# Linear layer, ternary top-k feed-forward block and three layer normalisations

A Trainium2 kernel in raw Bass, and a series of changes to it. Each change is traced through the code, then its result is given.

The kernel walks 32 tiles of 128 tokens through a software pipeline in which each engine runs its own unrolled loop over the step `s`, and each stage handles a tile at a fixed lag from `s`. PE forms the first product in `u_ps`, the hidden scores in `z_ps` and the output product in one of three `o_ps` banks. ACT and Pool search a per-row threshold by repeated sign counts, and DVE evacuates the scores into six `z_sb` slots, picks the exact top-k threshold and masks. The masked tile is split into fp16 high and low parts in `hh`, which SP transposes for PE; `general` redoes the selection exactly when a row's threshold was not confirmed. Counting semaphores order the engines and guard slot reuse; inside `general`, drains order DVE's own steps.

## The inputs

The reference program's inputs, by name, type and shape:

~~~text
L0_attn_x: float32 [8, 512, 512]
L0_attn_W: float32 [512, 512]
L0_attn_target_W: float32 [512, 512]
L0_attn_delta_W: float32 [512, 512]
L0_ffn_W_syn: float32 [2048, 512]
L0_ffn_b_syn: float32 [2048]
L0_ffn_W_out: float32 [512, 2048]
L0_ffn_b_out: float32 [512]
L0_ffn_gamma: float32 [512]
L0_ffn_beta: float32 [512]
~~~

## The kernel

This version passes the check below.

~~~python
import concourse.bass as bass
from concourse import mybir
from contextlib import ExitStack
FP32 = mybir.dt.float32
FP16 = mybir.dt.float16
I32 = mybir.dt.int32
ALU = mybir.AluOpType
ACT = mybir.ActivationFunctionType
AX = mybir.AxisListType.X
P = 128
TOK, D, N = 4096, 512, 2048
TILES = TOK // P
PAIRS = TILES // 2
KD = D // P
KN = N // P
QB = 4
HALF = N // 2
NZ = 256
BANK = 512
TOPK = max(1, int(N * (1.0 - 0.9)))
LN_EPS = 1e-5
H_LIMIT = 16384.0
X_SCALE = 512.0
U_SCALE = X_SCALE * X_SCALE
VAR_EPS = LN_EPS * X_SCALE * X_SCALE
ROUNDS = 5
SPREAD = 1.2945
MIDDLE = TOPK - 4.5
SIGN_MID = 2 * MIDDLE - N
SLOPE = 0.9 / (2 * N * 0.1755)
DAMP = 0.4
GATE = 8.5
LOWEST = -3.0e38
EARLY, BETWEEN = 30, 8
L_SEL, L_MM3, L_LN2, L_OUT = 2, 3, 4, 4
A_X, A_LN1, A_MM1 = 1, 3, 3
LAST = TILES - 1 + L_OUT
ZS, XS, OS = 6, 8, 3
TAIL = 4
def live(t):
    return 0 <= t < TILES
def upto(t):
    return min(max(t + 1, 0), TILES)
def postln_kernel(nc, x, xT, wT, dwT, w_synT, b_syn, w_outT, b_out, gamma, beta, out):
    ctx = ExitStack()
    with ctx:
        def sb(name, shape, dt=FP32):
            return ctx.enter_context(nc.sbuf_tensor(name, shape, dt))
        def pb(name, shape, dt=FP32):
            return ctx.enter_context(nc.psum_tensor(name, shape, dt))
        def sem(name):
            return ctx.enter_context(nc.semaphore(name))
        def wait(eng, s, value):
            if value > 0:
                eng.wait_ge(s, value)
        t_syn = sb("t_syn", [P, KD, N], FP16)
        t_out = sb("t_out", [P, KN, D], FP16)
        weff = sb("weff", [P, KD, D])
        bias_z = sb("bias_z", [P, N])
        vecs = sb("vecs", [P, 3, D])
        bout_s, gamma_s, beta_s = vecs[:, 0, :], vecs[:, 1, :], vecs[:, 2, :]
        ones = sb("ones", [P, P])
        place = sb("place", [P, 8])
        cst = sb("cst", [P, 4])
        xT_sb = sb("xT_sb", [P, 2, KD, 2 * P])
        x1s = sb("x1s", [P, XS, D])
        x1b = sb("x1b", [P, 2, D])
        x1g = sb("x1g", [P, 2, D])
        xh = sb("xh", [P, 2, 2, D], FP16)
        xhT = sb("xhT", [P, 2, 2 * KD, P], FP16)
        z_sb = sb("z_sb", [P, ZS, N])
        w_sb = sb("w_sb", [P, N])
        hh = sb("hh", [P, 2, 2, N], FP16)
        hT = sb("hT", [P, 2, 2, KN, P], FP16)
        junk = sb("junk", [P, 2, N], FP16)
        junk_ln = sb("junk_ln", [P, 3, D], FP16)
        y_sb = sb("y_sb", [P, 2, D])
        sums = sb("sums", [P, 2, 2])
        nmean = sb("nmean", [P, 2, 2])
        ss = sb("ss", [P, 2, 3])
        var = sb("var", [P, 2, 3])
        rs = sb("rs", [P, 2, 3])
        b3 = sb("b3", [P, 2])
        t_col = sb("t_col", [P, 2, ROUNDS])
        base = sb("base", [P, 2])
        slope = sb("slope", [P, 2, ROUNDS])
        dev = sb("dev", [P, 2, ROUNDS])
        signs = sb("signs", [P, 2, ROUNDS])
        tmp = sb("tmp", [P, 4])
        start = sb("start", [P, 5])
        m8 = sb("m8", [P, 2, 8])
        pick = sb("pick", [P, 2, 8])
        thr = sb("thr", [P, 2])
        hit = sb("hit", [P, 2])
        ok = sb("ok", [P, 2])
        flag = sb("flag", [1, 1], I32)
        psyn = sb("psyn", [P, KD + 1])
        nsyn = sb("nsyn", [P, 1])
        pout = sb("pout", [P, KD])
        wsum = sb("wsum", [P, KD])
        wmean = sb("wmean", [P, KD])
        part = sb("part", [P, 3])
        part_out = sb("part_out", [P, 1])
        sc = sb("sc", [P, 20])
        b_in = sb("b_in", [P, KN])
        b_sq = sb("b_sq", [P, KN])
        z_ps = pb("z_ps", [P, 2, HALF])
        u_ps = pb("u_ps", [P, BANK])
        o_ps = [pb(f"o_ps{k}", [P, BANK]) for k in range(OS)]
        neg_syn = hT[:, 0, 0, :, :].rearrange("p k t -> p (k t)")
        neg_out = hT[:, 1, 1, :, :].rearrange("p k t -> p (k t)")
        side = [hT[:, j, 1 - j, 8 * k:8 * (k + 1), :].rearrange("p k t -> p (k t)") for j in range(2) for k in range(2)]
        syn_in = [z_sb[:, k, :] for k in range(KD)]
        out_in = [hh[:, k, :, :].rearrange("p h n -> p (h n)").bitcast(FP32) for k in range(2)] + \
                 [z_sb[:, KD + k, :] for k in range(2)]
        dw_in = w_sb[:, :].rearrange("p (k n) -> p k n", k=KD)
        ident = y_sb[:, 0, 0:P]
        x_loaded = [sem(f"x_loaded{j}") for j in range(2)]
        weff_loaded = [sem(f"weff_loaded{h}") for h in range(2)]
        syn_loaded = [sem(f"syn_loaded{k}") for k in range(KD)]
        out_loaded = [sem(f"out_loaded{k}") for k in range(KD)]
        vec_loaded = sem("vec_loaded")
        bsyn_loaded = sem("bsyn_loaded")
        b_loaded = sem("b_loaded")
        stored = [sem(f"stored{j}") for j in range(2)]
        pool_setup = sem("pool_setup")
        consts_made = sem("consts_made")
        weff_made = sem("weff_made")
        vecs_made = sem("vecs_made")
        abs_summed = sem("abs_summed")
        nnz_summed = sem("nnz_summed")
        part_summed = sem("part_summed")
        sums_ready = sem("sums_ready")
        scaled = sem("scaled")
        over = sem("over")
        t_syn_made = sem("t_syn_made")
        t_out_made = sem("t_out_made")
        setup_step = sem("setup_step")
        b_norm2 = sem("b_norm2")
        b_norm = sem("b_norm")
        sigma_var = sem("sigma_var")
        sigma_step = sem("sigma_step")
        u_ready = sem("u_ready")
        sq_done = [sem(f"sq_done{k}") for k in range(3)]
        r_mean = sem("r_mean")
        v_mean = sem("v_mean")
        ln_var = sem("ln_var")
        rs_ready = sem("rs_ready")
        b3_ready = sem("b3_ready")
        x1_ready = sem("x1_ready")
        x_hi = sem("x_hi")
        x_lo = sem("x_lo")
        xT_done = [sem(f"xT_done{j}") for j in range(2)]
        z_ready = sem("z_ready")
        z_evac = sem("z_evac")
        counted = sem("counted")
        t_first = sem("t_first")
        base_made = sem("base_made")
        t_second = sem("t_second")
        update_step = sem("update_step")
        updated = [sem(f"updated{r}") for r in (2, 3)]
        masked = sem("masked")
        max8_done = sem("max8_done")
        thr_made = sem("thr_made")
        selected = sem("selected")
        flag_ready = sem("flag_ready")
        flag_read = sem("flag_read")
        h_made = sem("h_made")
        h_hi = sem("h_hi")
        h_lo = sem("h_lo")
        hiT = [[sem(f"hiT{j}{i}") for i in range(j + 1)] for j in range(2)]
        loT = [[sem(f"loT{j}{i}") for i in range(j + 1)] for j in range(2)]
        x1b_made = sem("x1b_made")
        x1g_made = sem("x1g_made")
        m3_done = sem("m3_done")
        r_made = sem("r_made")
        centred = sem("centred")
        v_made = sem("v_made")
        y_ready = sem("y_ready")
        def ln_no(s):
            return s + A_LN1 + 1
        def count_no(t, r):
            s = t + (r == ROUNDS - 1)
            whole = 4 * upto(s - 1) + upto(s - 2)
            order = [0] * live(s) + [4] * live(s - 1) + [1, 2, 3] * live(s)
            if s == 1:
                order = [0, 1, 4, 2, 3]
            return whole + order.index(r) + 1
        def parts(t):
            return [slice(0, HALF), slice(HALF, N)] if t == TILES - 1 else [slice(0, N)]
        def chunks(cut):
            return slice(cut.start // P, cut.stop // P)
        def flag_at(t):
            if t < OS:
                return o_ps[t][0:1, 0:1]
            return z_ps[0:1, 1, 0:1]
        block = ctx.enter_context(nc.Block())
        @block.sync
        def _(sp):
            xT_v = xT.rearrange("(k p) t -> p k t", p=P)
            out_v = out.rearrange("(t p) d -> p t d", p=P)
            syn_v = w_synT.rearrange("(k p) n -> p k n", p=P)
            outw_v = w_outT.rearrange("(k p) d -> p k d", p=P)
            def load(pair):
                j = pair % 2
                wait(sp, u_ready, 2 * pair - 2)
                sp.dma_start(xT_sb[:, j, :, :], xT_v[:, :, pair * 2 * P:(pair + 1) * 2 * P]).then_inc(x_loaded[j], 16)
            def load_out(k):
                dst = out_in[k].rearrange("p (c d) -> p c d", d=D)
                sp.dma_start(dst, outw_v[:, QB * k:QB * (k + 1), :]).then_inc(out_loaded[k], 16)
            wT_v, dwT_v = (a.rearrange("(k p) n -> p k n", p=P) for a in (wT, dwT))
            for h in range(2):
                sp.dma_start(weff[:, 2 * h:2 * h + 2, :], wT_v[:, 2 * h:2 * h + 2, :]).then_inc(weff_loaded[h], 16)
                sp.dma_start(dw_in[:, 2 * h:2 * h + 2, :], dwT_v[:, 2 * h:2 * h + 2, :]).then_inc(weff_loaded[h], 16)
            load(0)
            sp.dma_start(b_in[:, :], b_syn.rearrange("(p a) -> p a", p=P)).then_inc(b_loaded, 16)
            for k in range(KD):
                sp.dma_start(syn_in[k], syn_v[:, k, :]).then_inc(syn_loaded[k], 16)
            def transpose_x(t):
                j = t % 2
                sp.wait_ge(x_hi, t + 1)
                sp.wait_ge(x_lo, t + 1)
                wait(sp, z_ready, 2 * t - 2)
                sp.dma_start_transpose(out=xhT[:, j, :, :], in_=xh[:, j, :, :].rearrange("p h d -> p (h d)"))\
                    .then_inc(xT_done[j], 16)
            def transpose_hi(t):
                j = t % 2
                for i, cut in enumerate(parts(t)):
                    sp.wait_ge(h_hi, t + 1 + i)
                    wait(sp, m3_done, t - 1)
                    sp.dma_start_transpose(out=hT[:, j, 0, chunks(cut), :], in_=hh[:, j, 0, cut]).then_inc(hiT[j][i], 16)
            def transpose_lo(t):
                j = t % 2
                for i, cut in enumerate(parts(t)):
                    sp.wait_ge(h_lo, t + 1 + i)
                    wait(sp, m3_done, t - 1)
                    sp.dma_start_transpose(out=hT[:, j, 1, chunks(cut), :], in_=hh[:, j, 1, cut]).then_inc(loT[j][i], 16)
            def store(t):
                j = t % 2
                sp.wait_ge(y_ready, t + 1)
                sp.dma_start(out_v[:, t:t + 1, :], y_sb[:, j:j + 1, :]).then_inc(stored[j], 16)
            transpose_x(0)
            sp.dma_start(bias_z[:, :], b_syn.rearrange("(a n) -> a n", a=1).broadcast_to([P, N]))\
                .then_inc(bsyn_loaded, 16)
            load(1)
            load_out(0)
            load_out(1)
            load_out(2)
            transpose_x(1)
            load_out(3)
            for k, src in enumerate((b_out, gamma, beta)):
                sp.dma_start(vecs[:, k, :], src.rearrange("(a n) -> a n", a=1).broadcast_to([P, D])).then_inc(vec_loaded, 16)
            load(2)
            for s in range(1, LAST + 2):
                if s % 2 and (s + 5) // 2 < PAIRS:
                    load((s + 5) // 2)
                if live(s + A_X):
                    transpose_x(s + A_X)
                if live(s - L_SEL):
                    transpose_hi(s - L_SEL)
                    transpose_lo(s - L_SEL)
                if live(s - 1 - L_OUT):
                    store(s - 1 - L_OUT)
            for j in range(2):
                sp.wait_ge(stored[j], 16 * (TILES // 2))
        @block.gpsimd
        def _(pool):
            g = nc.gpsimd
            made = 0
            for ap, value in ((ident, 0.0), (ones[:, :], 1.0), (cst[:, 0:3], -0.5), (cst[:, 3:4], 0.5),
                              (sums[:, :, :], 0.0), (ss[:, :, :], 0.0), (nmean[:, :, :], 0.0)):
                g.memset(ap, value).then_inc(pool_setup, 1)
                made += 1
            for k in range(8):
                g.memset(place[:, k:k + 1], float(N - 2 * (TOPK - 1 - k))).then_inc(pool_setup, 1)
                made += 1
            pool.wait_ge(pool_setup, made)
            g.affine_select(out=ident, in_=ident, compare_op=ALU.not_equal, fill=1.0, base=0,
                            pattern=[[-1, P]], channel_multiplier=1).then_inc(consts_made, 1)
            pool.wait_ge(consts_made, 1)
            def bias_norm():
                pool.wait_ge(b_norm2, 1)
                g.tensor_tensor(sc[:, 3:4], sc[:, 16:17], cst[:, 3:4], ALU.pow).then_inc(b_norm, 1)
            def sigma():
                pool.wait_ge(sigma_var, 1)
                g.tensor_tensor(start[:, 0:1], sc[:, 14:15], cst[:, 3:4], ALU.pow).then_inc(sigma_step, 1)
                pool.wait_ge(sigma_step, 1)
                g.tensor_scalar(start[:, 1:2], start[:, 0:1], SPREAD, sc[:, 17:18], ALU.mult, ALU.add).then_inc(sigma_step, 1)
                g.tensor_scalar(start[:, 2:3], start[:, 0:1], -SLOPE, None, ALU.mult).then_inc(sigma_step, 1)
                pool.wait_ge(sigma_step, 3)
                g.tensor_scalar(start[:, 3:4], start[:, 2:3], SIGN_MID, start[:, 1:2], ALU.mult, ALU.add).then_inc(sigma_step, 1)
                g.tensor_scalar(start[:, 4:5], start[:, 2:3], SIGN_MID, None, ALU.mult).then_inc(sigma_step, 1)
                pool.wait_ge(sigma_step, 5)
            def mean_r(t):
                pool.wait_ge(r_made, t + 1)
                wait(pool, sq_done[1], t - 1)
                g.tensor_scalar(nmean[:, 0, t % 2:t % 2 + 1], sums[:, 0, t % 2:t % 2 + 1], -1.0 / D, None, ALU.mult)\
                    .then_inc(r_mean, 1)
            def mean_v(t):
                pool.wait_ge(v_made, t + 1)
                wait(pool, sq_done[2], t - 1)
                g.tensor_scalar(nmean[:, 1, t % 2:t % 2 + 1], sums[:, 1, t % 2:t % 2 + 1], -1.0 / D, None, ALU.mult)\
                    .then_inc(v_mean, 1)
            def scales(s):
                j, a, l, e = s % 2, s + A_LN1, s - L_MM3, s - L_OUT
                wait(pool, sq_done[0], upto(a))
                wait(pool, sq_done[1], upto(l))
                wait(pool, sq_done[2], upto(e))
                g.tensor_scalar(var[:, j, :], ss[:, j, :], 1.0 / D, VAR_EPS, ALU.mult, ALU.add).then_inc(ln_var, 1)
                pool.wait_ge(ln_var, ln_no(s))
                g.tensor_tensor(rs[:, j, :], var[:, j, :], cst[:, 0:3], ALU.pow).then_inc(rs_ready, 1)
                if live(e):
                    pool.wait_ge(rs_ready, ln_no(s))
                    pool.wait_ge(v_mean, e + 1)
                    g.tensor_tensor(b3[:, j:j + 1], nmean[:, 1, e % 2:e % 2 + 1], rs[:, j, 2:3], ALU.mult).then_inc(b3_ready, 1)
            def add_bout(t):
                pool.wait_ge(x1_ready, t + 1)
                wait(pool, r_made, t - 1)
                g.tensor_tensor(x1b[:, t % 2, :], x1s[:, t % XS, :], bout_s, ALU.add).then_inc(x1b_made, 1)
            def add_beta(t):
                wait(pool, v_made, t - 1)
                g.tensor_tensor(x1g[:, t % 2, :], x1s[:, t % XS, :], beta_s, ALU.add).then_inc(x1g_made, 1)
            steps_made = [0]
            def step(ins):
                steps_made[0] += 1
                ins.then_inc(update_step, 1)
                return steps_made[0]
            def second_base(t):
                pool.wait_ge(t_first, t + 1)
                g.tensor_tensor(base[:, t % 2:t % 2 + 1], t_col[:, t % 2, 1:2], start[:, 4:5], ALU.add).then_inc(base_made, 1)
            def update(t, r):
                j = t % 2
                signed, new, old = signs[:, j, r:r + 1], dev[:, j, r:r + 1], dev[:, j, r - 1:r]
                before = slope[:, j, r - 1:r] if r > 2 else start[:, 2:3]
                q = [tmp[:, k:k + 1] for k in range(4)]
                if r == 2:
                    pool.wait_ge(counted, count_no(t, 1))
                    made_old = step(g.tensor_scalar(old, signs[:, j, r - 1:r], SIGN_MID, None, ALU.add))
                    pool.wait_ge(update_step, made_old)
                pool.wait_ge(counted, count_no(t, r))
                crossed = step(g.tensor_scalar(q[0], signed, SIGN_MID, old, ALU.add, ALU.mult))
                made_dev = step(g.tensor_scalar(new, signed, SIGN_MID, None, ALU.add))
                pool.wait_ge(update_step, crossed)
                damp = step(g.tensor_scalar(q[1], q[0], 0.0, -DAMP, ALU.is_lt, ALU.mult))
                move = new
                if r == ROUNDS - 2:
                    pool.wait_ge(update_step, made_dev)
                    squared = step(g.tensor_scalar(q[2], new, new, None, ALU.mult))
                pool.wait_ge(update_step, damp)
                damped = step(g.tensor_scalar(slope[:, j, r:r + 1], q[1], before, before, ALU.mult, ALU.add))
                if r == ROUNDS - 2:
                    pool.wait_ge(update_step, squared)
                    move = q[3]
                    far = step(g.tensor_scalar(move, q[2], GATE ** 2, new, ALU.is_gt, ALU.mult))
                    pool.wait_ge(update_step, far)
                    wait(pool, selected, t - 1)
                else:
                    pool.wait_ge(t_second, t + 1)
                    pool.wait_ge(update_step, damped)
                g.tensor_scalar(t_col[:, j, r + 1:r + 2], move, slope[:, j, r:r + 1], t_col[:, j, r:r + 1],
                                ALU.mult, ALU.add).then_inc(updated[r - 2], 1)
                pool.wait_ge(updated[r - 2], t + 1)
            scales(-3)
            scales(-2)
            bias_norm()
            sigma()
            scales(-1)
            for s in range(LAST + 1):
                l, e = s - L_MM3, s - L_OUT
                if s > TILES and live(l):
                    add_beta(l)
                if live(l):
                    mean_r(l)
                if live(s):
                    second_base(s)
                if live(l + 1):
                    if l + 1 == 0:
                        pool.wait_ge(vecs_made, 1)
                    add_bout(l + 1)
                if live(s + A_LN1) or live(l) or live(e):
                    scales(s)
                if s <= TILES and live(l):
                    add_beta(l)
                if live(s):
                    update(s, 2)
                if live(l):
                    mean_v(l)
                if live(s):
                    update(s, 3)
        @block.scalar
        def _(act):
            a_ = nc.scalar
            def sum_syn(k, i, n):
                act.wait_ge(syn_loaded[k], 16)
                wait(act, abs_summed, i - 1)
                a_.activation(junk[:, i % 2, 0:n], syn_in[k][:, 0:n], ACT.Abs, accum_out=psyn[:, k:k + 1]).then_inc(abs_summed, 1)
            def sign_syn(i):
                c, k = divmod(i, KD)
                act.wait_ge(scaled, 1)
                wait(act, t_syn_made, i - 3)
                a_.activation(side[i % 4], syn_in[k][:, c * HALF:(c + 1) * HALF], ACT.Sign, bias=sc[:, 2:3])\
                    .then_inc(over, 1)
            def sum_out(k):
                act.wait_ge(out_loaded[k], 16)
                act.wait_ge(nnz_summed, 1)
                act.wait_ge(abs_summed, 2 + k)
                a_.activation(junk[:, k % 2, :], out_in[k], ACT.Abs, accum_out=pout[:, k:k + 1]).then_inc(abs_summed, 1)
            def sum_nnz():
                act.wait_ge(t_syn_made, KD)
                act.wait_ge(abs_summed, 2)
                a_.activation(junk[:, 0, 0:KD * NZ].rearrange("p (k n) -> p k n", k=KD), t_syn[:, :, 0:NZ], ACT.Square,
                              accum_out=nsyn[:, :]).then_inc(nnz_summed, 1)
            def square1(s, t):
                act.wait_ge(u_ready, t + 1)
                wait(act, ln_var, ln_no(s - 2))
                wait(act, sq_done[0], t)
                a_.activation(junk_ln[:, 0, :], u_ps[:, :], ACT.Square, scale=1.0 / X_SCALE,
                              accum_out=ss[:, s % 2, 0:1]).then_inc(sq_done[0], 1)
            def square2(s, t):
                act.wait_ge(r_mean, t + 1)
                wait(act, ln_var, ln_no(s - 2))
                wait(act, sq_done[1], t)
                a_.activation(junk_ln[:, 1, :], o_ps[t % OS][:, :], ACT.Square, bias=nmean[:, 0, t % 2:t % 2 + 1],
                              accum_out=ss[:, s % 2, 1:2]).then_inc(sq_done[1], 1)
            def square3(s, t):
                act.wait_ge(v_mean, t + 1)
                wait(act, ln_var, ln_no(s - 2))
                wait(act, sq_done[2], t)
                a_.activation(junk_ln[:, 2, :], o_ps[t % OS][:, :], ACT.Square, bias=nmean[:, 1, t % 2:t % 2 + 1],
                              accum_out=ss[:, s % 2, 2:3]).then_inc(sq_done[2], 1)
            def count(t, r):
                j = t % 2
                if r == 0:
                    act.wait_ge(z_evac, 2 * t + 2)
                    act.wait_ge(sigma_step, 5)
                    act.wait_ge(nnz_summed, 1)
                    act.wait_ge(abs_summed, 4)
                    at = start[:, 1:2]
                else:
                    at = t_col[:, j, r:r + 1]
                    if r == 1:
                        act.wait_ge(t_first, t + 1)
                    elif r == 2:
                        act.wait_ge(t_second, t + 1)
                    else:
                        act.wait_ge(updated[r - 3], t + 1)
                    if r == ROUNDS - 1:
                        wait(act, selected, t - 1)
                n = count_no(t, r)
                wait(act, counted, n - 2)
                a_.activation(junk[:, n % 2, :], z_sb[:, t % ZS, :], ACT.Sign, bias=at, scale=-1.0,
                              accum_out=signs[:, j, r:r + 1]).then_inc(counted, 1)
            def first_step(t):
                act.wait_ge(counted, count_no(t, 0))
                a_.activation(t_col[:, t % 2, 1:2], signs[:, t % 2, 0:1], ACT.Identity,
                              bias=start[:, 3:4], scale=start[:, 2:3]).then_inc(t_first, 1)
            def second_step(t):
                act.wait_ge(counted, count_no(t, 1))
                act.wait_ge(base_made, t + 1)
                a_.activation(t_col[:, t % 2, 2:3], signs[:, t % 2, 1:2], ACT.Identity,
                              bias=base[:, t % 2:t % 2 + 1], scale=start[:, 2:3]).then_inc(t_second, 1)
            def ln1_out(s, t):
                act.wait_ge(rs_ready, ln_no(s))
                wait(act, x1g_made, t - XS + 1)
                a_.activation(x1s[:, t % XS, :], u_ps[:, :], ACT.Copy, scale=rs[:, s % 2, 0:1]).then_inc(x1_ready, 1)
            def hi_x(t):
                act.wait_ge(x1_ready, t + 1)
                wait(act, xT_done[t % 2], 16 * (t // 2))
                a_.activation(xh[:, t % 2, 0, :], x1s[:, t % XS, :], ACT.Copy).then_inc(x_hi, 1)
            def ln3_out(s, t):
                act.wait_ge(b3_ready, t + 1)
                wait(act, stored[t % 2], 16 * (t // 2))
                a_.activation(y_sb[:, t % 2, :], o_ps[t % OS][:, :], ACT.Identity, bias=b3[:, s % 2:s % 2 + 1],
                              scale=rs[:, s % 2, 2:3]).then_inc(y_ready, 1)
            def hi_h(t):
                wait(act, h_lo, t - 1)
                wait(act, hiT[t % 2][0], 16 * (t // 2))
                for i, cut in enumerate(parts(t)):
                    act.wait_ge(h_made, t + 1 + i)
                    a_.activation(hh[:, t % 2, 0, cut], z_sb[:, t % ZS, cut], ACT.Copy, scale=sc[:, 6:7]).then_inc(h_hi, 1)
            square1(-3, 0)
            ln1_out(-3, 0)
            hi_x(0)
            sum_syn(2, 0, N)
            sum_syn(3, 1, HALF)
            square1(-2, 1)
            sign_syn(0)
            sign_syn(1)
            sign_syn(2)
            ln1_out(-2, 1)
            hi_x(1)
            sign_syn(3)
            sign_syn(4)
            sum_nnz()
            for i in range(5, 8):
                sign_syn(i)
            sum_out(0)
            square1(-1, 2)
            sum_out(1)
            count(0, 0)
            first_step(0)
            ln1_out(-1, 2)
            hi_x(2)
            count(0, 1)
            second_step(0)
            square1(0, 3)
            count(0, 2)
            ln1_out(0, 3)
            count(0, 3)
            hi_x(3)
            for s in range(1, LAST + 1):
                l, e, a = s - L_MM3, s - L_OUT, s + A_LN1
                if live(s):
                    count(s, 0)
                if live(s):
                    first_step(s)
                if live(a):
                    square1(s, a)
                if s == TILES:
                    count(s - 1, 4)
                if live(l):
                    square2(s, l)
                if live(s - 1) and 1 < s < TILES:
                    count(s - 1, 4)
                if live(s):
                    count(s, 1)
                    second_step(s)
                if s == 1:
                    count(0, 4)
                if live(s):
                    count(s, 2)
                if live(a):
                    ln1_out(s, a)
                if live(s - 1):
                    hi_h(s - 1)
                if live(s):
                    count(s, 3)
                if live(a):
                    hi_x(a)
                if live(e):
                    ln3_out(s, e)
                if live(l):
                    square3(s + 1, l)
        @block.vector
        def _(dve):
            v = nc.vector
            nstep = [0]
            def link(ins):
                nstep[0] += 1
                ins.then_inc(setup_step, 1)
                dve.wait_ge(setup_step, nstep[0])
            def syn_weights(i):
                c, k = divmod(i, KD)
                below_lo = neg_syn[:, (i % 2) * HALF:(i % 2 + 1) * HALF]
                wait(dve, t_syn_made, i - 1)
                link(v.tensor_scalar(below_lo, syn_in[k][:, c * HALF:(c + 1) * HALF], sc[:, 2:3], -1.0, ALU.is_lt, ALU.mult))
                dve.wait_ge(over, i + 1)
                v.tensor_tensor(t_syn[:, k, c * HALF:(c + 1) * HALF], side[i % 4], below_lo, ALU.max).then_inc(t_syn_made, 1)
            def first_weights(h):
                ks = range(2 * h, 2 * h + 2)
                dve.wait_ge(weff_loaded[h], 32)
                for k in ks:
                    v.scalar_tensor_tensor(weff[:, k, :], weff[:, k, :], 1.0, dw_in[:, k, :], ALU.mult, ALU.add,
                                           accum_out=wsum[:, k:k + 1]).then_inc(setup_step, 1)
                nstep[0] += 2
                dve.wait_ge(setup_step, nstep[0])
                dve.wait_ge(consts_made, 1)
                for k in ks:
                    at = weff[:, k, k * P:(k + 1) * P]
                    v.tensor_tensor(at, at, ident, ALU.add).then_inc(setup_step, 1)
                nstep[0] += 2
                link(v.tensor_scalar(wmean[:, 2 * h:2 * h + 2], wsum[:, 2 * h:2 * h + 2], 1.0, -U_SCALE / D, ALU.add, ALU.mult))
                for k in ks:
                    v.tensor_scalar(weff[:, k, :], weff[:, k, :], U_SCALE, wmean[:, k:k + 1], ALU.mult, ALU.add)\
                        .then_inc(weff_made, 1)
            def sum_syn(k, n0, i):
                dve.wait_ge(syn_loaded[k], 16)
                src = syn_in[k][:, n0:N]
                link(v.scalar_tensor_tensor(w_sb[:, n0:N], src, -1.0, src, ALU.mult, ALU.max, accum_out=psyn[:, i:i + 1]))
            def first_sums():
                dve.wait_ge(b_loaded, 16)
                v.tensor_reduce(part[:, 1:2], b_in[:, :], AX, ALU.add).then_inc(setup_step, 1)
                nstep[0] += 1
                link(v.tensor_tensor(b_sq[:, :], b_in[:, :], b_in[:, :], ALU.mult))
                link(v.tensor_reduce(part[:, 2:3], b_sq[:, :], AX, ALU.add))
            def syn_scale():
                dve.wait_ge(abs_summed, 2)
                v.tensor_reduce(part[:, 0:1], psyn[:, :], AX, ALU.add).then_inc(part_summed, 1)
                dve.wait_ge(sums_ready, 1)
                link(v.tensor_scalar(sc[:, 0:1], o_ps[0][:, 0:1], 1.0 / (N * D), None, ALU.mult))
                link(v.tensor_scalar(sc[:, 1:2], sc[:, 0:1], 1e-8, 0.5, ALU.add, ALU.mult))
                v.tensor_scalar(sc[:, 2:3], sc[:, 1:2], -1.0, None, ALU.mult).then_inc(scaled, 1)
                dve.wait_ge(scaled, 1)
                v.tensor_copy(sc[:, 16:17], o_ps[0][:, 2:3]).then_inc(b_norm2, 1)
                link(v.tensor_scalar(sc[:, 17:18], o_ps[0][:, 1:2], 1.0 / N, None, ALU.mult))
            def scaling():
                dve.wait_ge(b_norm, 1)
                link(v.scalar_tensor_tensor(sc[:, 4:5], sc[:, 0:1], float(D), sc[:, 3:4], ALU.mult, ALU.add))
                link(v.tensor_scalar(sc[:, 4:5], sc[:, 4:5], 1e-20, None, ALU.max))
                link(v.tensor_scalar(sc[:, 5:6].bitcast(I32), sc[:, 4:5].bitcast(I32), 0x7F800000, None,
                                     ALU.bitwise_and))
                link(v.reciprocal(sc[:, 6:7], sc[:, 5:6]))
                link(v.tensor_scalar(sc[:, 6:7], sc[:, 6:7], H_LIMIT, None, ALU.mult))
            def spread():
                v.tensor_scalar(sc[:, 7:8], sc[:, 0:1], 1.0 / X_SCALE, None, ALU.mult).then_inc(setup_step, 1)
                v.tensor_scalar(sc[:, 12:13], sc[:, 16:17], 1.0 / N, None, ALU.mult).then_inc(setup_step, 1)
                v.tensor_scalar(sc[:, 13:14], sc[:, 17:18], sc[:, 17:18], None, ALU.mult).then_inc(setup_step, 1)
                v.tensor_scalar(sc[:, 15:16], sc[:, 0:1], sc[:, 0:1], 1.0 / NZ, ALU.mult, ALU.mult).then_inc(setup_step, 1)
                nstep[0] += 4
                dve.wait_ge(setup_step, nstep[0])
                link(v.tensor_tensor(sc[:, 12:13], sc[:, 12:13], sc[:, 13:14], ALU.subtract))
                link(v.tensor_scalar(sc[:, 12:13], sc[:, 12:13], 0.0, None, ALU.max))
            def spread_out():
                dve.wait_ge(sums_ready, 2)
                v.scalar_tensor_tensor(sc[:, 14:15], o_ps[1][:, 0:1], sc[:, 15:16], sc[:, 12:13], ALU.mult, ALU.add)\
                    .then_inc(sigma_var, 1)
            def sum_out(k):
                dve.wait_ge(out_loaded[k], 16)
                link(v.scalar_tensor_tensor(w_sb[:, :], out_in[k], -1.0, out_in[k], ALU.mult, ALU.max,
                                            accum_out=pout[:, k:k + 1]))
            def out_part():
                dve.wait_ge(abs_summed, 4)
                v.tensor_reduce(part_out[:, :], pout[:, :], AX, ALU.add).then_inc(part_summed, 1)
            def out_scale():
                dve.wait_ge(sums_ready, 3)
                link(v.tensor_scalar(sc[:, 8:9], o_ps[2][:, 0:1], 1.0 / (N * D), None, ALU.mult))
                link(v.tensor_scalar(sc[:, 9:10], sc[:, 8:9], 1e-8, 0.5, ALU.add, ALU.mult))
                link(v.tensor_scalar(sc[:, 10:11], sc[:, 9:10], -1.0, None, ALU.mult))
                link(v.tensor_scalar(sc[:, 11:12], sc[:, 5:6], sc[:, 8:9], X_SCALE / H_LIMIT, ALU.mult, ALU.mult))
            def out_weights(k):
                wait(dve, t_out_made, k)
                link(v.tensor_scalar(neg_out, out_in[k], sc[:, 10:11], None, ALU.is_lt))
                v.scalar_tensor_tensor(t_out[:, QB * k:QB * (k + 1), :].rearrange("p c d -> p (c d)"), out_in[k],
                                       sc[:, 9:10], neg_out, ALU.is_gt, ALU.subtract).then_inc(t_out_made, 1)
            def scale_vecs():
                dve.wait_ge(vec_loaded, 48)
                v.tensor_scalar(vecs[:, :, :], vecs[:, :, :], X_SCALE, None, ALU.mult).then_inc(vecs_made, 1)
            def lo_h(t):
                j = t % 2
                wait(dve, loT[j][0], 16 * (t // 2))
                for i, cut in enumerate(parts(t)):
                    dve.wait_ge(h_hi, t + 1 + i)
                    v.scalar_tensor_tensor(hh[:, j, 1, cut], z_sb[:, t % ZS, cut], sc[:, 6:7], hh[:, j, 0, cut], ALU.mult,
                                           ALU.subtract).then_inc(h_lo, 1)
            def below(t):
                dve.wait_ge(updated[-1], t + 1)
                wait(dve, max8_done, t)
                z = z_sb[:, t % ZS, :]
                v.scalar_tensor_tensor(w_sb[:, :], z, t_col[:, t % 2, ROUNDS - 1:ROUNDS], z, ALU.is_le, ALU.mult)\
                    .then_inc(masked, 1)
            def top8(t):
                dve.wait_ge(masked, t + 1)
                v.max(out=m8[:, t % 2, :], in_=w_sb[:, :]).then_inc(max8_done, 1)
            def select(t):
                j = t % 2
                said = signs[:, j, ROUNDS - 1:ROUNDS]
                dve.wait_ge(max8_done, t + 1)
                dve.wait_ge(counted, count_no(t, 4))
                v.tensor_scalar(pick[:, j, :], place[:, :], said, None, ALU.is_equal, ALU.add,
                                accum_out=hit[:, j:j + 1]).then_inc(thr_made, 1)
                dve.wait_ge(thr_made, 2 * t + 1)
                v.scalar_tensor_tensor(ok[:, j:j + 1], m8[:, j, 0:1], t_col[:, j, ROUNDS - 1:ROUNDS], hit[:, j:j + 1],
                                       ALU.is_lt, ALU.mult).then_inc(selected, 1)
                v.scalar_tensor_tensor(pick[:, j, :], place[:, :], said, m8[:, j, :],
                                       ALU.is_equal, ALU.mult, accum_out=thr[:, j:j + 1]).then_inc(thr_made, 1)
            def evac(t, c):
                dve.wait_ge(z_ready, 2 * t + c + 1)
                if t == 0:
                    dve.wait_ge(bsyn_loaded, 16)
                if c == 0:
                    wait(dve, h_lo, t - ZS + 1)
                if t == KD:
                    dve.wait_ge(t_out_made, KD)
                v.scalar_tensor_tensor(z_sb[:, t % ZS, c * HALF:(c + 1) * HALF], z_ps[:, c, :], sc[:, 7:8],
                                       bias_z[:, c * HALF:(c + 1) * HALF], ALU.mult, ALU.add).then_inc(z_evac, 1)
            def lo_x(t):
                j = t % 2
                dve.wait_ge(x_hi, t + 1)
                wait(dve, xT_done[j], 16 * (t // 2))
                v.tensor_tensor(xh[:, j, 1, :], x1s[:, t % XS, :], xh[:, j, 0, :], ALU.subtract).then_inc(x_lo, 1)
            def general(t):
                j = t % 2
                dve.wait_ge(flag_ready, t + 1)
                v.tensor_copy(flag[:, :], flag_at(t)).then_inc(flag_read, 1)
                dve.wait_ge(flag_read, t + 1)
                good = dve.value_load(flag[0:1, 0:1], min_val=0, max_val=P)
                with dve.If(good != P):
                    v.tensor_copy(w_sb[:, :], z_sb[:, t % ZS, :])
                    dve.drain()
                    full, last = divmod(TOPK - 1, 8)
                    with dve.Fori(0, full):
                        v.max(out=m8[:, j, :], in_=w_sb[:, :])
                        dve.drain()
                        v.match_replace(out=w_sb[:, :], in_to_replace=m8[:, j, :], in_values=w_sb[:, :],
                                        imm_value=LOWEST)
                        dve.drain()
                    v.max(out=m8[:, j, :], in_=w_sb[:, :])
                    dve.drain()
                    v.tensor_scalar(thr[:, j:j + 1], m8[:, j, last:last + 1], 0.0, None, ALU.max)
                    dve.drain()
            def hidden(t):
                dve.wait_ge(thr_made, 2 * t + 2)
                for cut in parts(t):
                    z = z_sb[:, t % ZS, cut]
                    v.scalar_tensor_tensor(z, z, thr[:, t % 2:t % 2 + 1], z, ALU.is_ge, ALU.mult).then_inc(h_made, 1)
            def centre(s, t):
                dve.wait_ge(rs_ready, ln_no(s - 1))
                if t == 0:
                    dve.wait_ge(vecs_made, 1)
                v.scalar_tensor_tensor(o_ps[t % OS][:, :], o_ps[t % OS][:, :], nmean[:, 0, t % 2:t % 2 + 1], gamma_s,
                                       ALU.add, ALU.mult).then_inc(centred, 1)
            def add_v(s, t):
                dve.wait_ge(centred, t + 1)
                dve.wait_ge(x1g_made, t + 1)
                wait(dve, v_mean, t - 1)
                v.scalar_tensor_tensor(o_ps[t % OS][:, :], o_ps[t % OS][:, :], rs[:, (s - 1) % 2, 1:2], x1g[:, t % 2, :],
                                       ALU.mult, ALU.add, accum_out=sums[:, 1, t % 2:t % 2 + 1]).then_inc(v_made, 1)
            def add_r(t):
                dve.wait_ge(m3_done, t + 1)
                dve.wait_ge(x1b_made, t + 1)
                wait(dve, r_mean, t - 1)
                v.scalar_tensor_tensor(o_ps[t % OS][:, :], o_ps[t % OS][:, :], sc[:, 11:12], x1b[:, t % 2, :],
                                       ALU.mult, ALU.add, accum_out=sums[:, 0, t % 2:t % 2 + 1]).then_inc(r_made, 1)
            first_weights(0)
            first_weights(1)
            first_sums()
            sum_syn(0, 0, 0)
            lo_x(0)
            sum_syn(1, 0, 1)
            sum_syn(3, HALF, KD)
            syn_scale()
            for i in range(3):
                syn_weights(i)
            spread()
            syn_weights(3)
            lo_x(1)
            for i in range(4, 7):
                syn_weights(i)
            spread_out()
            evac(0, 0)
            syn_weights(7)
            evac(0, 1)
            scaling()
            sum_out(2)
            evac(1, 0)
            sum_out(3)
            out_part()
            lo_x(2)
            evac(1, 1)
            out_scale()
            out_weights(0)
            below(0)
            top8(0)
            out_weights(1)
            select(0)
            lo_x(3)
            evac(2, 0)
            general(0)
            hidden(0)
            scale_vecs()
            evac(2, 1)
            out_weights(2)
            lo_h(0)
            out_weights(3)
            for s in range(3, LAST + 1):
                f, l, d, a = s - L_SEL, s - L_MM3, s - L_LN2, s + A_X
                if s == 3:
                    evac(s, 0)
                if live(f):
                    below(f)
                    top8(f)
                if live(a):
                    lo_x(a)
                if live(f):
                    select(f)
                if live(d):
                    centre(s, d)
                if live(f):
                    general(f)
                    hidden(f)
                if live(d):
                    add_v(s, d)
                if live(s) and s > 3:
                    evac(s, 0)
                if live(f):
                    lo_h(f)
                if live(s):
                    evac(s, 1)
                if live(l):
                    add_r(l)
        @block.tensor
        def _(pe):
            mm = nc.tensor.matmul
            def mm1(t):
                j = (t // 2) % 2
                pe.wait_ge(x_loaded[j], 16 * (t // 4 + 1))
                wait(pe, x1_ready, t)
                for k in range(KD):
                    if t == 0:
                        pe.wait_ge(weff_made, k + 1)
                    last = mm(u_ps[:, :], xT_sb[:, j, k, (t % 2) * P:(t % 2 + 1) * P], weff[:, k, :],
                              start=k == 0, stop=k == KD - 1)
                last.then_inc(u_ready, 1)
            def mm2(t, c):
                j = t % 2
                if c == 0:
                    pe.wait_ge(xT_done[j], 16 * (t // 2 + 1))
                if c == 1 and OS <= t - L_SEL:
                    pe.wait_ge(flag_read, t - L_SEL + 1)
                wait(pe, z_evac, 2 * t + c - 1)
                for k in range(KD):
                    if t == 0:
                        pe.wait_ge(t_syn_made, c * KD + k + 1)
                    for h in range(2):
                        for b in range(HALF // BANK):
                            n0 = c * HALF + b * BANK
                            last = mm(z_ps[:, c, b * BANK:(b + 1) * BANK], xhT[:, j, h * KD + k, :],
                                      t_syn[:, k, n0:n0 + BANK], start=k == 0 and h == 0,
                                      stop=k == KD - 1 and h == 1)
                last.then_inc(z_ready, 1)
            def mm3_hi(t):
                j = t % 2
                wait(pe, y_ready, t - OS + 1)
                if t < OS:
                    pe.wait_ge(flag_read, t + 1)
                for i, cut in enumerate(parts(t)):
                    pe.wait_ge(hiT[j][i], 16 if i else 16 * (t // 2 + 1))
                    for c in range(cut.start // P, cut.stop // P):
                        mm(o_ps[t % OS][:, :], hT[:, j, 0, c, :], t_out[:, c, :], start=c == 0, stop=False)
            def mm3_lo(t):
                j = t % 2
                for i, cut in enumerate(parts(t)):
                    pe.wait_ge(loT[j][i], 16 if i else 16 * (t // 2 + 1))
                    for c in range(cut.start // P, cut.stop // P):
                        last = mm(o_ps[t % OS][:, :], hT[:, j, 1, c, :], t_out[:, c, :], start=False, stop=c == KN - 1)
                last.then_inc(m3_done, 1)
            def flags(t):
                pe.wait_ge(selected, t + 1)
                wait(pe, flag_read, t)
                if t >= OS:
                    pe.wait_ge(z_evac, 2 * upto(t + 1))
                mm(flag_at(t), ones[:, 0:1], ok[:, t % 2:t % 2 + 1], start=True, stop=True).then_inc(flag_ready, 1)
            def total(dst, src, made, count):
                pe.wait_ge(made, count)
                mm(dst, ones[:, :], src, start=True, stop=True).then_inc(sums_ready, 1)
            def keep_busy(n):
                for _ in range(n):
                    mm(z_ps[:, 1, BANK:BANK + P], ones[:, :], ones[:, :], start=True, stop=True)
            pe.wait_ge(consts_made, 1)
            keep_busy(EARLY)
            mm1(0)
            keep_busy(BETWEEN)
            mm1(1)
            keep_busy(BETWEEN)
            total(o_ps[0][:, 0:3], part[:, :], part_summed, 1)
            keep_busy(BETWEEN)
            mm2(0, 0)
            total(o_ps[1][:, 0:1], nsyn[:, :], nnz_summed, 1)
            mm1(2)
            mm2(0, 1)
            mm2(1, 0)
            mm1(3)
            mm2(1, 1)
            total(o_ps[2][:, 0:1], part_out[:, :], part_summed, 2)
            mm1(4)
            for s in range(2, LAST + 1):
                f, l = s - L_SEL, s - L_MM3
                if live(s):
                    mm2(s, 0)
                if live(s) and not OS <= f:
                    mm2(s, 1)
                if live(l):
                    if l == 0:
                        pe.wait_ge(t_out_made, KD)
                    mm3_hi(l)
                if live(f):
                    flags(f)
                if live(l):
                    mm3_lo(l)
                if live(s) and OS <= f:
                    mm2(s, 1)
                if live(s + A_MM1):
                    mm1(s + A_MM1)
_INS = ["x", "xT", "wT", "dwT", "w_synT", "b_syn", "w_outT", "b_out", "gamma", "beta"]
def kernel(L0_attn_x, L0_attn_W, L0_attn_target_W, L0_attn_delta_W, L0_ffn_W_syn, L0_ffn_b_syn, L0_ffn_W_out,
           L0_ffn_b_out, L0_ffn_gamma, L0_ffn_beta):
    import numpy as np
    import concourse.bacc as bacc
    from concourse.bass_utils import run_bass_kernel_spmd
    x = np.asarray(L0_attn_x)
    shape = x.shape
    x = x.reshape(TOK, D)
    host = {"x": x, "xT": x.T, "wT": np.asarray(L0_attn_W).T, "dwT": np.asarray(L0_attn_delta_W).T,
            "w_synT": np.asarray(L0_ffn_W_syn).T, "b_syn": np.asarray(L0_ffn_b_syn),
            "w_outT": np.asarray(L0_ffn_W_out).T, "b_out": np.asarray(L0_ffn_b_out),
            "gamma": np.asarray(L0_ffn_gamma), "beta": np.asarray(L0_ffn_beta)}
    nc = bacc.Bacc("TRN2", target_bir_lowering=False, num_devices=1)
    arrays, args = {}, []
    for name in _INS:
        a = np.ascontiguousarray(host[name])
        arrays[f"in_{name}"] = a
        args.append(nc.dram_tensor(f"in_{name}", a.shape, mybir.dt.from_np(a.dtype), kind="ExternalInput").ap())
    args.append(nc.dram_tensor("out_y", (TOK, D), FP32, kind="ExternalOutput").ap())
    postln_kernel(nc, *args)
    r = run_bass_kernel_spmd(nc, [arrays], core_ids=[0])
    return r.results[0]["out_y"].reshape(shape)
~~~

## The check

Each version is built for the chip and then run in the instruction-level simulator with its race detector on. The run must end, and the outputs must be finite and agree with the reference within bounds. A version can fail by a data race (a PSUM bank conflict among them), a semaphore race, a deadlock, NaN or inf, wrong values, a read of memory that it has not written, or a refusal by the build. The simulator fills memory that was never written with NaN and refuses most reads of bytes that still belong to an earlier tile.

## Change 1, to the kernel above

This one passes the check and is taken as given; some later changes start from it.

~~~diff
--- before.py
+++ after.py
@@ -166,6 +166,7 @@
         flag_ready = sem("flag_ready")
         flag_read = sem("flag_read")
         h_made = sem("h_made")
+        h_checked = sem("h_checked")
         h_hi = sem("h_hi")
         h_lo = sem("h_lo")
         hiT = [[sem(f"hiT{j}{i}") for i in range(j + 1)] for j in range(2)]
@@ -225,6 +226,7 @@
                     .then_inc(xT_done[j], 16)
             def transpose_hi(t):
                 j = t % 2
+                sp.wait_ge(h_checked, t + 1)
                 for i, cut in enumerate(parts(t)):
                     sp.wait_ge(h_hi, t + 1 + i)
                     wait(sp, m3_done, t - 1)
@@ -477,7 +479,7 @@
                 wait(act, hiT[t % 2][0], 16 * (t // 2))
                 for i, cut in enumerate(parts(t)):
                     act.wait_ge(h_made, t + 1 + i)
-                    a_.activation(hh[:, t % 2, 0, cut], z_sb[:, t % ZS, cut], ACT.Copy, scale=sc[:, 6:7]).then_inc(h_hi, 1)
+                    a_.activation(hh[:, t % 2, 0, cut], w_sb[:, cut], ACT.Copy, scale=sc[:, 6:7]).then_inc(h_hi, 1)
             square1(-3, 0)
             ln1_out(-3, 0)
             hi_x(0)
@@ -640,11 +642,12 @@
                 wait(dve, loT[j][0], 16 * (t // 2))
                 for i, cut in enumerate(parts(t)):
                     dve.wait_ge(h_hi, t + 1 + i)
-                    v.scalar_tensor_tensor(hh[:, j, 1, cut], z_sb[:, t % ZS, cut], sc[:, 6:7], hh[:, j, 0, cut], ALU.mult,
+                    v.scalar_tensor_tensor(hh[:, j, 1, cut], w_sb[:, cut], sc[:, 6:7], hh[:, j, 0, cut], ALU.mult,
                                            ALU.subtract).then_inc(h_lo, 1)
             def below(t):
                 dve.wait_ge(updated[-1], t + 1)
                 wait(dve, max8_done, t)
+                wait(dve, h_lo, t)
                 z = z_sb[:, t % ZS, :]
                 v.scalar_tensor_tensor(w_sb[:, :], z, t_col[:, t % 2, ROUNDS - 1:ROUNDS], z, ALU.is_le, ALU.mult)\
                     .then_inc(masked, 1)
@@ -668,7 +671,7 @@
                 if t == 0:
                     dve.wait_ge(bsyn_loaded, 16)
                 if c == 0:
-                    wait(dve, h_lo, t - ZS + 1)
+                    wait(dve, h_made, t - ZS + 1)
                 if t == KD:
                     dve.wait_ge(t_out_made, KD)
                 v.scalar_tensor_tensor(z_sb[:, t % ZS, c * HALF:(c + 1) * HALF], z_ps[:, c, :], sc[:, 7:8],
@@ -678,14 +681,22 @@
                 dve.wait_ge(x_hi, t + 1)
                 wait(dve, xT_done[j], 16 * (t // 2))
                 v.tensor_tensor(xh[:, j, 1, :], x1s[:, t % XS, :], xh[:, j, 0, :], ALU.subtract).then_inc(x_lo, 1)
+            def hidden(t):
+                dve.wait_ge(thr_made, 2 * t + 2)
+                for cut in parts(t):
+                    z = z_sb[:, t % ZS, cut]
+                    v.scalar_tensor_tensor(w_sb[:, cut], z, thr[:, t % 2:t % 2 + 1], z, ALU.is_ge, ALU.mult).then_inc(h_made, 1)
             def general(t):
                 j = t % 2
+                z = z_sb[:, t % ZS, :]
                 dve.wait_ge(flag_ready, t + 1)
                 v.tensor_copy(flag[:, :], flag_at(t)).then_inc(flag_read, 1)
                 dve.wait_ge(flag_read, t + 1)
                 good = dve.value_load(flag[0:1, 0:1], min_val=0, max_val=P)
                 with dve.If(good != P):
-                    v.tensor_copy(w_sb[:, :], z_sb[:, t % ZS, :])
+                    dve.wait_ge(h_hi, t + len(parts(t)))
+                    dve.drain()
+                    v.tensor_copy(w_sb[:, :], z)
                     dve.drain()
                     full, last = divmod(TOPK - 1, 8)
                     with dve.Fori(0, full):
@@ -698,11 +709,11 @@
                     dve.drain()
                     v.tensor_scalar(thr[:, j:j + 1], m8[:, j, last:last + 1], 0.0, None, ALU.max)
                     dve.drain()
-            def hidden(t):
-                dve.wait_ge(thr_made, 2 * t + 2)
-                for cut in parts(t):
-                    z = z_sb[:, t % ZS, cut]
-                    v.scalar_tensor_tensor(z, z, thr[:, t % 2:t % 2 + 1], z, ALU.is_ge, ALU.mult).then_inc(h_made, 1)
+                    v.scalar_tensor_tensor(w_sb[:, :], z, thr[:, j:j + 1], z, ALU.is_ge, ALU.mult)
+                    dve.drain()
+                    v.tensor_scalar(hh[:, j, 0, :], w_sb[:, :], sc[:, 6:7], None, ALU.mult)
+                    dve.drain()
+                dve.sem_inc(h_checked, 1)
             def centre(s, t):
                 dve.wait_ge(rs_ready, ln_no(s - 1))
                 if t == 0:
@@ -755,8 +766,8 @@
             select(0)
             lo_x(3)
             evac(2, 0)
+            hidden(0)
             general(0)
-            hidden(0)
             scale_vecs()
             evac(2, 1)
             out_weights(2)
@@ -776,8 +787,8 @@
                 if live(d):
                     centre(s, d)
                 if live(f):
+                    hidden(f)
                     general(f)
-                    hidden(f)
                 if live(d):
                     add_v(s, d)
                 if live(s) and s > 3:
~~~

## Change 2, on top of change 1

This one passes the check and is taken as given; a later change starts from it.

~~~diff
--- before.py
+++ after.py
@@ -23,6 +23,7 @@
 X_SCALE = 512.0
 U_SCALE = X_SCALE * X_SCALE
 VAR_EPS = LN_EPS * X_SCALE * X_SCALE
+SS_SCALE = 1.0 / D ** 3
 ROUNDS = 5
 SPREAD = 1.2945
 MIDDLE = TOPK - 4.5
@@ -32,6 +33,7 @@
 GATE = 8.5
 LOWEST = -3.0e38
 EARLY, BETWEEN = 30, 8
+LATE = {31: 8, 32: 18}
 L_SEL, L_MM3, L_LN2, L_OUT = 2, 3, 4, 4
 A_X, A_LN1, A_MM1 = 1, 3, 3
 LAST = TILES - 1 + L_OUT
@@ -295,12 +297,12 @@
                 pool.wait_ge(sigma_step, 5)
             def mean_r(t):
                 pool.wait_ge(r_made, t + 1)
-                wait(pool, sq_done[1], t - 1)
+                wait(pool, centred, t - 1)
                 g.tensor_scalar(nmean[:, 0, t % 2:t % 2 + 1], sums[:, 0, t % 2:t % 2 + 1], -1.0 / D, None, ALU.mult)\
                     .then_inc(r_mean, 1)
             def mean_v(t):
                 pool.wait_ge(v_made, t + 1)
-                wait(pool, sq_done[2], t - 1)
+                wait(pool, b3_ready, t - 1)
                 g.tensor_scalar(nmean[:, 1, t % 2:t % 2 + 1], sums[:, 1, t % 2:t % 2 + 1], -1.0 / D, None, ALU.mult)\
                     .then_inc(v_mean, 1)
             def scales(s):
@@ -514,14 +516,14 @@
                 l, e, a = s - L_MM3, s - L_OUT, s + A_LN1
                 if live(s):
                     count(s, 0)
-                if live(s):
-                    first_step(s)
-                if live(a):
-                    square1(s, a)
                 if s == TILES:
                     count(s - 1, 4)
                 if live(l):
                     square2(s, l)
+                if live(a):
+                    square1(s, a)
+                if live(s):
+                    first_step(s)
                 if live(s - 1) and 1 < s < TILES:
                     count(s - 1, 4)
                 if live(s):
@@ -533,16 +535,18 @@
                     count(s, 2)
                 if live(a):
                     ln1_out(s, a)
+                if s == TILES:
+                    ln3_out(s, e)
                 if live(s - 1):
                     hi_h(s - 1)
                 if live(s):
                     count(s, 3)
                 if live(a):
                     hi_x(a)
-                if live(e):
-                    ln3_out(s, e)
                 if live(l):
                     square3(s + 1, l)
+                if live(e) and s != TILES:
+                    ln3_out(s, e)
         @block.vector
         def _(dve):
             v = nc.vector
@@ -683,9 +687,11 @@
                 v.tensor_tensor(xh[:, j, 1, :], x1s[:, t % XS, :], xh[:, j, 0, :], ALU.subtract).then_inc(x_lo, 1)
             def hidden(t):
                 dve.wait_ge(thr_made, 2 * t + 2)
-                for cut in parts(t):
+                for i, cut in enumerate(parts(t)):
                     z = z_sb[:, t % ZS, cut]
                     v.scalar_tensor_tensor(w_sb[:, cut], z, thr[:, t % 2:t % 2 + 1], z, ALU.is_ge, ALU.mult).then_inc(h_made, 1)
+                    if i == 0:
+                        general(t)
             def general(t):
                 j = t % 2
                 z = z_sb[:, t % ZS, :]
@@ -694,7 +700,7 @@
                 dve.wait_ge(flag_read, t + 1)
                 good = dve.value_load(flag[0:1, 0:1], min_val=0, max_val=P)
                 with dve.If(good != P):
-                    dve.wait_ge(h_hi, t + len(parts(t)))
+                    dve.wait_ge(h_hi, t + 1)
                     dve.drain()
                     v.tensor_copy(w_sb[:, :], z)
                     dve.drain()
@@ -714,22 +720,26 @@
                     v.tensor_scalar(hh[:, j, 0, :], w_sb[:, :], sc[:, 6:7], None, ALU.mult)
                     dve.drain()
                 dve.sem_inc(h_checked, 1)
-            def centre(s, t):
-                dve.wait_ge(rs_ready, ln_no(s - 1))
+            def centre(t):
+                dve.wait_ge(r_mean, t + 1)
+                dve.wait_ge(sq_done[1], t + 1)
                 if t == 0:
                     dve.wait_ge(vecs_made, 1)
                 v.scalar_tensor_tensor(o_ps[t % OS][:, :], o_ps[t % OS][:, :], nmean[:, 0, t % 2:t % 2 + 1], gamma_s,
                                        ALU.add, ALU.mult).then_inc(centred, 1)
             def add_v(s, t):
                 dve.wait_ge(centred, t + 1)
+                dve.wait_ge(rs_ready, ln_no(s - 1))
                 dve.wait_ge(x1g_made, t + 1)
                 wait(dve, v_mean, t - 1)
+                wait(dve, sq_done[2], t - 1)
                 v.scalar_tensor_tensor(o_ps[t % OS][:, :], o_ps[t % OS][:, :], rs[:, (s - 1) % 2, 1:2], x1g[:, t % 2, :],
                                        ALU.mult, ALU.add, accum_out=sums[:, 1, t % 2:t % 2 + 1]).then_inc(v_made, 1)
             def add_r(t):
                 dve.wait_ge(m3_done, t + 1)
                 dve.wait_ge(x1b_made, t + 1)
                 wait(dve, r_mean, t - 1)
+                wait(dve, sq_done[1], t - 1)
                 v.scalar_tensor_tensor(o_ps[t % OS][:, :], o_ps[t % OS][:, :], sc[:, 11:12], x1b[:, t % 2, :],
                                        ALU.mult, ALU.add, accum_out=sums[:, 0, t % 2:t % 2 + 1]).then_inc(r_made, 1)
             first_weights(0)
@@ -767,7 +777,6 @@
             lo_x(3)
             evac(2, 0)
             hidden(0)
-            general(0)
             scale_vecs()
             evac(2, 1)
             out_weights(2)
@@ -784,11 +793,12 @@
                     lo_x(a)
                 if live(f):
                     select(f)
-                if live(d):
-                    centre(s, d)
+                if live(d) and f != TILES - 1:
+                    centre(d)
                 if live(f):
                     hidden(f)
-                    general(f)
+                if f == TILES - 1:
+                    centre(d)
                 if live(d):
                     add_v(s, d)
                 if live(s) and s > 3:
@@ -854,9 +864,9 @@
             def total(dst, src, made, count):
                 pe.wait_ge(made, count)
                 mm(dst, ones[:, :], src, start=True, stop=True).then_inc(sums_ready, 1)
-            def keep_busy(n):
+            def keep_busy(n, bank=z_ps[:, 1, BANK:BANK + P]):
                 for _ in range(n):
-                    mm(z_ps[:, 1, BANK:BANK + P], ones[:, :], ones[:, :], start=True, stop=True)
+                    mm(bank, ones[:, :], ones[:, :], start=True, stop=True)
             pe.wait_ge(consts_made, 1)
             keep_busy(EARLY)
             mm1(0)
@@ -892,6 +902,9 @@
                     mm2(s, 1)
                 if live(s + A_MM1):
                     mm1(s + A_MM1)
+                if s in LATE:
+                    pe.wait_ge(x1_ready, TILES)
+                    keep_busy(LATE[s], u_ps[:, 0:P])
 _INS = ["x", "xT", "wT", "dwT", "w_synT", "b_syn", "w_outT", "b_out", "gamma", "beta"]
 def kernel(L0_attn_x, L0_attn_W, L0_attn_target_W, L0_attn_delta_W, L0_ffn_W_syn, L0_ffn_b_syn, L0_ffn_W_out,
            L0_ffn_b_out, L0_ffn_gamma, L0_ffn_beta):
~~~

## Change 3, on top of change 1

~~~diff
--- before.py
+++ after.py
@@ -647,7 +647,6 @@
             def below(t):
                 dve.wait_ge(updated[-1], t + 1)
                 wait(dve, max8_done, t)
-                wait(dve, h_lo, t)
                 z = z_sb[:, t % ZS, :]
                 v.scalar_tensor_tensor(w_sb[:, :], z, t_col[:, t % 2, ROUNDS - 1:ROUNDS], z, ALU.is_le, ALU.mult)\
                     .then_inc(masked, 1)
~~~

The change removes below's wait on h_lo, which stood before its write of the masked scores into w_sb. Two things are to be checked: whether hi_h of the previous tile has finished reading w_sb on ACT before below writes it, and whether lo_h's read of w_sb, on the same queue as below, is ordered before that write without the semaphore.

`hi_h(t - 1)` reads `w_sb` on ACT and raises `h_hi`. On DVE, `lo_h(t - 1)` starts only once `h_hi` has reached t, and `below(t)` stands later in the same queue. DVE has therefore seen ACT's read complete before it writes, and the first place holds.

`lo_h(t - 1)` reads `w_sb[:, cut]` and reports completion on `h_lo` alone. `below(t)` now waits for `updated[-1]`, raised by Pool, and for `max8_done` at t, raised by `top8(t - 1)`, which precedes `lo_h(t - 1)`. From tile 2 on, `evac` (while tiles remain) and `add_r(t - 2)` stand between them; the latter's `m3_done` reaches back through `transpose_lo(t - 2)` only to an older `lo_h`. For tile 1 the `link` in `out_weights(3)` still closes the gap, but from `below(2)` on nothing does.

Issue order is not completion order, so the write of `w_sb` is unordered with that read: a data race. On a chip the Vector queue is a strict FIFO and at least one whole operation stands between, so it is the detector's rule that is broken.

Verdict: it fails with a data race.

Result: the version failed with a data race.

~~~text
RaceCondition: Single-core race (core 0)
WRITE(w_sb) without proper synchronization with prior op READ(w_sb) which is DVE instruction #98, but this WRITE is only synchronized with DVE instructions through #97.
Prior Instruction I-4066 : DVE TensorScalarPtr wait:S[h_hi]>=2 out=[dt.float16@hh_set+6144:[[8192, 128], [1, 2048]]] in=[dt.float32@w_sb_set:[[2048, 128], [1, 2048]], dt.float32@sc_set+6:[[20, 128], [1, 1]], dt.float16@hh_set+4096:[[8192, 128], [1, 2048]]] op0=AluOpType.mult reverse0=False op1=AluOpType.subtract reverse1=False apply_transpose=False is_tensor_scalar_addr=False is_scalar_tensor_tensor=True is_tensor_tensor_scan=False negate_second_output=False  update:S[h_lo]++1
[cut]
~~~

## Change 4, on top of change 2

~~~diff
--- before.py
+++ after.py
@@ -33,7 +33,6 @@
 GATE = 8.5
 LOWEST = -3.0e38
 EARLY, BETWEEN = 30, 8
-LATE = {31: 8, 32: 18}
 L_SEL, L_MM3, L_LN2, L_OUT = 2, 3, 4, 4
 A_X, A_LN1, A_MM1 = 1, 3, 3
 LAST = TILES - 1 + L_OUT
@@ -310,7 +309,7 @@
                 wait(pool, sq_done[0], upto(a))
                 wait(pool, sq_done[1], upto(l))
                 wait(pool, sq_done[2], upto(e))
-                g.tensor_scalar(var[:, j, :], ss[:, j, :], 1.0 / D, VAR_EPS, ALU.mult, ALU.add).then_inc(ln_var, 1)
+                g.tensor_scalar(var[:, j, :], ss[:, j, :], SS_SCALE, VAR_EPS, ALU.mult, ALU.add).then_inc(ln_var, 1)
                 pool.wait_ge(ln_var, ln_no(s))
                 g.tensor_tensor(rs[:, j, :], var[:, j, :], cst[:, 0:3], ALU.pow).then_inc(rs_ready, 1)
                 if live(e):
@@ -371,26 +370,23 @@
             scales(-1)
             for s in range(LAST + 1):
                 l, e = s - L_MM3, s - L_OUT
-                if s > TILES and live(l):
-                    add_beta(l)
+                if live(s):
+                    second_base(s)
                 if live(l):
                     mean_r(l)
-                if live(s):
-                    second_base(s)
                 if live(l + 1):
                     if l + 1 == 0:
                         pool.wait_ge(vecs_made, 1)
                     add_bout(l + 1)
                 if live(s + A_LN1) or live(l) or live(e):
                     scales(s)
-                if s <= TILES and live(l):
-                    add_beta(l)
                 if live(s):
                     update(s, 2)
+                    update(s, 3)
                 if live(l):
                     mean_v(l)
-                if live(s):
-                    update(s, 3)
+                if live(l + 1):
+                    add_beta(l + 1)
         @block.scalar
         def _(act):
             a_ = nc.scalar
@@ -418,19 +414,19 @@
                 act.wait_ge(u_ready, t + 1)
                 wait(act, ln_var, ln_no(s - 2))
                 wait(act, sq_done[0], t)
-                a_.activation(junk_ln[:, 0, :], u_ps[:, :], ACT.Square, scale=1.0 / X_SCALE,
+                a_.activation(junk_ln[:, 0, :], u_ps[:, :], ACT.Square, scale=D / X_SCALE,
                               accum_out=ss[:, s % 2, 0:1]).then_inc(sq_done[0], 1)
             def square2(s, t):
-                act.wait_ge(r_mean, t + 1)
+                act.wait_ge(r_made, t + 1)
                 wait(act, ln_var, ln_no(s - 2))
                 wait(act, sq_done[1], t)
-                a_.activation(junk_ln[:, 1, :], o_ps[t % OS][:, :], ACT.Square, bias=nmean[:, 0, t % 2:t % 2 + 1],
+                a_.activation(junk_ln[:, 1, :], o_ps[t % OS][:, :], ACT.Square, bias=sums[:, 0, t % 2:t % 2 + 1], scale=-float(D),
                               accum_out=ss[:, s % 2, 1:2]).then_inc(sq_done[1], 1)
             def square3(s, t):
-                act.wait_ge(v_mean, t + 1)
+                act.wait_ge(v_made, t + 1)
                 wait(act, ln_var, ln_no(s - 2))
                 wait(act, sq_done[2], t)
-                a_.activation(junk_ln[:, 2, :], o_ps[t % OS][:, :], ACT.Square, bias=nmean[:, 1, t % 2:t % 2 + 1],
+                a_.activation(junk_ln[:, 2, :], o_ps[t % OS][:, :], ACT.Square, bias=sums[:, 1, t % 2:t % 2 + 1], scale=-float(D),
                               accum_out=ss[:, s % 2, 2:3]).then_inc(sq_done[2], 1)
             def count(t, r):
                 j = t % 2
@@ -535,8 +531,6 @@
                     count(s, 2)
                 if live(a):
                     ln1_out(s, a)
-                if s == TILES:
-                    ln3_out(s, e)
                 if live(s - 1):
                     hi_h(s - 1)
                 if live(s):
@@ -545,7 +539,7 @@
                     hi_x(a)
                 if live(l):
                     square3(s + 1, l)
-                if live(e) and s != TILES:
+                if live(e):
                     ln3_out(s, e)
         @block.vector
         def _(dve):
@@ -864,9 +858,9 @@
             def total(dst, src, made, count):
                 pe.wait_ge(made, count)
                 mm(dst, ones[:, :], src, start=True, stop=True).then_inc(sums_ready, 1)
-            def keep_busy(n, bank=z_ps[:, 1, BANK:BANK + P]):
+            def keep_busy(n):
                 for _ in range(n):
-                    mm(bank, ones[:, :], ones[:, :], start=True, stop=True)
+                    mm(z_ps[:, 1, BANK:BANK + P], ones[:, :], ones[:, :], start=True, stop=True)
             pe.wait_ge(consts_made, 1)
             keep_busy(EARLY)
             mm1(0)
@@ -902,9 +896,6 @@
                     mm2(s, 1)
                 if live(s + A_MM1):
                     mm1(s + A_MM1)
-                if s in LATE:
-                    pe.wait_ge(x1_ready, TILES)
-                    keep_busy(LATE[s], u_ps[:, 0:P])
 _INS = ["x", "xT", "wT", "dwT", "w_synT", "b_syn", "w_outT", "b_out", "gamma", "beta"]
 def kernel(L0_attn_x, L0_attn_W, L0_attn_target_W, L0_attn_delta_W, L0_ffn_W_syn, L0_ffn_b_syn, L0_ffn_W_out,
            L0_ffn_b_out, L0_ffn_gamma, L0_ffn_beta):
~~~

The change feeds square2 and square3 raw sums instead of nmean, rescales the squares and var with D and SS_SCALE, reorders Pool's steps, and drops the late filler matmuls. Two things are to be checked: whether the rescaled squares give the same variance from sums slots held until read, and whether the new order of second_base, mean_r, update, mean_v and add_beta closes no cycle of waits.

`square2` and `square3` now square `sums` minus D times the element. The mean is `sums` / D, so each result is D² times the old centred square. `square1` with `scale=D / X_SCALE` gains the same D². `scales` multiplies all three columns by `SS_SCALE`, 1/D³, which restores 1/D, and `VAR_EPS` keeps its weight. `sums` has two slots: `add_r(t)` waits for `r_mean` and `sq_done[1]` at t - 1, so both readers of tile t - 2 are done, and `add_v(t)` does likewise with `v_mean` and `sq_done[2]`.

`second_base(s)` awaits `first_step(s)`, which ACT issues behind `square2(s, l)`. That square now waits for `r_made` from DVE, so `mean_r` may stand after `second_base` on Pool.

`mean_v(l)` awaits `add_v(l)` in DVE step s + 1. That needs `add_beta(l)`, issued as `add_beta(l + 1)` at the end of Pool's step s - 1, then `centre(l)`, whose `mean_r(l)` precedes the updates. `hidden(s - 1)`, which ACT needs before `count(s, 3)`, rests on `update(s - 1, 3)`, one Pool step earlier. Every wait points backwards.

Verdict: it passes the check.

Result: the version passed the check.

## Change 5, to the kernel above

~~~diff
--- before.py
+++ after.py
@@ -867,7 +867,7 @@
                 f, l = s - L_SEL, s - L_MM3
                 if live(s):
                     mm2(s, 0)
-                if live(s) and not OS <= f:
+                if live(s) and not OS <= f < TILES - TAIL:
                     mm2(s, 1)
                 if live(l):
                     if l == 0:
@@ -877,7 +877,7 @@
                     flags(f)
                 if live(l):
                     mm3_lo(l)
-                if live(s) and OS <= f:
+                if live(s) and OS <= f < TILES - TAIL:
                     mm2(s, 1)
                 if live(s + A_MM1):
                     mm1(s + A_MM1)
~~~

The change moves mm2(s, 1) for the last tiles, where f is at least TILES - TAIL, ahead of mm3_hi and flags in the tensor queue. Two things are to be checked: whether the flag_read count that mm2 awaits can be reached from flags already issued, and whether the z_ps bank that flag_at shares with mm2 is evacuated before flags writes there.

When `OS <= t - L_SEL`, `mm2(t, 1)` begins with `pe.wait_ge(flag_read, t - L_SEL + 1)`. `TILES - TAIL` is 28, so at s = 30 the call now precedes `flags(28)` on PE and asks for `flag_read` at 29. PE has by then issued `flags(0)` to `flags(27)`, 28 increments of `flag_ready`. The 29th `flag_read` belongs to `general(28)` on DVE, whose `dve.wait_ge(flag_ready, t + 1)` asks for 29. The 29th `flag_ready` comes from `flags(28)`, which sits behind the stalled `mm2(30, 1)`. PE and DVE each hold the increment that the other needs, and the circle is closed.

`flag_at(28)` is `z_ps[0:1, 1, 0:1]`, inside the half that `mm2(30, 1)` fills. `flags(28)` waits for `z_evac` at 2 * `upto(29)` = 60, which covers tiles 0 to 29, while `evac(30, 1)` is the 62nd and follows `general(28)` on DVE. The flag would overwrite a score not yet evacuated. This second fault is never met, because PE stops at the wait in front of `mm2(30, 1)`.

Verdict: it deadlocks.

Result: the version deadlocked.

~~~text
DeadlockException: Deadlock detected!
simulate(): machine quiescent with 7 timeline(s) still parked — deadlock:
  Core 0: DVE waits for PE, PE waits for DVE.
  The program has branches, so an instruction said to be still to come may never run.
  Core 0: DVE is stuck at I-5783 (TensorCopy, kernel.py:684): flag_ready (Sem161) is 28 and must be >= 29. PE I-8484 (Matmult, kernel.py:842) would add 1, but comes 35 instructions after I-8446, where PE is stuck; 3 more instructions would add to it.
  Core 0: PE is stuck at I-8446 (EventSemaphore, just before kernel.py:817): flag_read (Sem162) is 28 and must be >= 29. DVE I-5783 (TensorCopy, kernel.py:684) would add 1, but DVE is stuck at it; 3 more instructions would add to it.
[cut]
~~~
